# Up and down filter convolutions on the tensor engine regrouped into shared accumulation groups with half-array matmuls for the edge blocks

A Trainium2 kernel in raw Bass, reviewed for correctness before it was run.

## The reference

~~~python
import numpy as np
import jax
import jax.numpy as jnp
def _softmax(x, axis=-1):
    return jax.nn.softmax(x, axis=axis)
def _gelu(x):
    return jax.nn.gelu(x, approximate=True)
def _silu(x):
    return jax.nn.silu(x)
def _sigmoid(x):
    return jax.nn.sigmoid(x)
def _layernorm(x, axis=-1, eps=1e-05):
    m = jnp.mean(x, axis=axis, keepdims=True)
    v = jnp.var(x, axis=axis, keepdims=True)
    return (x - m) / jnp.sqrt(v + eps)
def _scatter_add(tgt, idx, src, axis=0):
    return tgt.at[idx].add(src)
def _segment_sum(src, seg, n):
    return jax.ops.segment_sum(src, seg, n)
kernel_name = 'mk_conv_attn_hybrid_d2_conv_nhwc128_r4_d35eea'
def setup_inputs(seed: int=0):
    np.random.seed(seed)
    _w = jnp.asarray
    def _rec_inputs():
        import jax
        import jax.numpy as jnp
        _gk = jax.random.key(seed)
        x = 0.0001032 + 1 * jax.random.normal(jax.random.fold_in(_gk, 1), (16, 32, 32, 32), jnp.float32)
        return x
    x = _rec_inputs()
    def _L0_conv_setup():
        import jax, jax.numpy as jnp
        import numpy as np
        IN_SIZE = 32
        OUT_SIZE = 32
        FILTER_SIZE = 6
        UP_FACTOR = 2
        DN_FACTOR = 2
        SLOPE = 0.2
        GAIN = float(np.sqrt(2.0))
        def _firwin_kaiser(numtaps, cutoff, width, fs):
            nyq = 0.5 * fs
            atten = 2.285 * (numtaps - 1) * np.pi * (width / nyq) + 7.95
            if atten > 50:
                beta = 0.1102 * (atten - 8.7)
            elif atten > 21:
                beta = 0.5842 * (atten - 21) ** 0.4 + 0.07886 * (atten - 21)
            else:
                beta = 0.0
            c = cutoff / nyq
            alpha = 0.5 * (numtaps - 1)
            m = np.arange(numtaps) - alpha
            h = c * np.sinc(c * m)
            h *= np.kaiser(numtaps, beta)
            h /= h.sum()
            return h.astype(np.float32)
        def _make_filter(size, factor):
            taps = FILTER_SIZE * factor
            f1d = _firwin_kaiser(taps, size / 2.0001, size, size)
            f2d = np.outer(f1d, f1d)[None, None]
            return jnp.asarray(f2d, dtype=jnp.float32)
        def _conv_same(x, f):
            k = f.shape[-1]
            pl = (k - 1) // 2
            pr = k - 1 - pl
            return jax.lax.conv_general_dilated(x, f, (1, 1), [(pl, pr), (pl, pr)])
        key = jax.random.key(seed)
        x = jax.random.normal(key, (16, 32, IN_SIZE, IN_SIZE), dtype=jnp.float32)
        bias = jnp.zeros((1, 32, 1, 1), dtype=jnp.float32)
        up_filter = _make_filter(IN_SIZE, UP_FACTOR)
        dn_filter = _make_filter(OUT_SIZE, DN_FACTOR)
        return {'x': x, 'bias': bias, 'up_filter': up_filter, 'dn_filter': dn_filter}
    _L0_conv_all = _L0_conv_setup()
    _L0_conv_in = {k: v for k, v in _L0_conv_all.items() if k in ('bias', 'up_filter', 'dn_filter')}
    del _L0_conv_all
    def _L1_attn_setup():
        import jax, jax.numpy as jnp
        import numpy as np
        B, S, D = (4, 1024, 32)
        key = jax.random.key(seed)
        kx, kq, kk, kv = jax.random.split(key, 4)
        x = jax.random.normal(kx, (B, S, D), dtype=jnp.float32)
        Wq = jax.random.normal(kq, (D, D), dtype=jnp.float32) * (1.0 / np.sqrt(D))
        Wk = jax.random.normal(kk, (D, D), dtype=jnp.float32) * (1.0 / np.sqrt(D))
        Wv = jax.random.normal(kv, (D, D), dtype=jnp.float32) * (1.0 / np.sqrt(D))
        return {'x': x, 'Wq': Wq, 'Wk': Wk, 'Wv': Wv}
    _L1_attn_all = _L1_attn_setup()
    _L1_attn_in = {k: v for k, v in _L1_attn_all.items() if k in ('Wq', 'Wk', 'Wv')}
    del _L1_attn_all
    def _L1_ffn_setup():
        import jax, jax.numpy as jnp
        import numpy as np
        B, S, D, E, H, O, K = (128, 512, 32, 16, 128, 32, 8)
        key = jax.random.key(seed)
        k0, k1, k2, k3 = jax.random.split(key, 4)
        x = jax.random.normal(k0, (B, S, D), dtype=jnp.float32)
        gate_w = jax.random.normal(k1, (E, D), dtype=jnp.float32) * (1.0 / np.sqrt(D))
        gate_b = jnp.zeros((E,), dtype=jnp.float32)
        weight1 = jax.random.uniform(k2, (E, D + 1, H), dtype=jnp.float32, minval=-1.0, maxval=1.0) * (1.0 / np.sqrt(D + 1))
        weight2 = jax.random.uniform(k3, (E, H + 1, O), dtype=jnp.float32, minval=-1.0, maxval=1.0) * (1.0 / np.sqrt(H + 1))
        return {'x': x, 'gate_w': gate_w, 'gate_b': gate_b, 'weight1': weight1, 'weight2': weight2}
    _L1_ffn_all = _L1_ffn_setup()
    _L1_ffn_in = {k: v for k, v in _L1_ffn_all.items() if k in ('gate_w', 'gate_b', 'weight1', 'weight2')}
    del _L1_ffn_all
    return {'x': x, 'L0_conv_bias': _L0_conv_in['bias'], 'L0_conv_up_filter': _L0_conv_in['up_filter'], 'L0_conv_dn_filter': _L0_conv_in['dn_filter'], 'L1_attn_Wq': _L1_attn_in['Wq'], 'L1_attn_Wk': _L1_attn_in['Wk'], 'L1_attn_Wv': _L1_attn_in['Wv'], 'L1_ffn_gate_w': _L1_ffn_in['gate_w'], 'L1_ffn_gate_b': _L1_ffn_in['gate_b'], 'L1_ffn_weight1': _L1_ffn_in['weight1'], 'L1_ffn_weight2': _L1_ffn_in['weight2']}
def reference(x, L0_conv_bias, L0_conv_up_filter, L0_conv_dn_filter, L1_attn_Wq, L1_attn_Wk, L1_attn_Wv, L1_ffn_gate_w, L1_ffn_gate_b, L1_ffn_weight1, L1_ffn_weight2):
    import jax
    import jax.numpy as jnp
    def _L0_conv_ref(x, bias, up_filter, dn_filter):
        import jax, jax.numpy as jnp
        import numpy as np
        IN_SIZE = 32
        OUT_SIZE = 32
        FILTER_SIZE = 6
        UP_FACTOR = 2
        DN_FACTOR = 2
        SLOPE = 0.2
        GAIN = float(np.sqrt(2.0))
        def _firwin_kaiser(numtaps, cutoff, width, fs):
            nyq = 0.5 * fs
            atten = 2.285 * (numtaps - 1) * np.pi * (width / nyq) + 7.95
            if atten > 50:
                beta = 0.1102 * (atten - 8.7)
            elif atten > 21:
                beta = 0.5842 * (atten - 21) ** 0.4 + 0.07886 * (atten - 21)
            else:
                beta = 0.0
            c = cutoff / nyq
            alpha = 0.5 * (numtaps - 1)
            m = np.arange(numtaps) - alpha
            h = c * np.sinc(c * m)
            h *= np.kaiser(numtaps, beta)
            h /= h.sum()
            return h.astype(np.float32)
        def _make_filter(size, factor):
            taps = FILTER_SIZE * factor
            f1d = _firwin_kaiser(taps, size / 2.0001, size, size)
            f2d = np.outer(f1d, f1d)[None, None]
            return jnp.asarray(f2d, dtype=jnp.float32)
        def _conv_same(x, f):
            k = f.shape[-1]
            pl = (k - 1) // 2
            pr = k - 1 - pl
            return jax.lax.conv_general_dilated(x, f, (1, 1), [(pl, pr), (pl, pr)])
        B, C, H, W = x.shape
        x = x + bias
        x = x.reshape(B * C, 1, H, W)
        x = jnp.repeat(jnp.repeat(x, UP_FACTOR, axis=2), UP_FACTOR, axis=3)
        x = _conv_same(x, up_filter)
        x = jax.nn.leaky_relu(x, negative_slope=SLOPE) * GAIN
        x = _conv_same(x, dn_filter)
        x = x[:, :, ::DN_FACTOR, ::DN_FACTOR]
        return x.reshape(B, C, OUT_SIZE, OUT_SIZE)
    def _L1_attn_ref(x, Wq, Wk, Wv):
        import jax, jax.numpy as jnp
        import numpy as np
        B, S, D = (4, 1024, 32)
        b, s, d = x.shape
        q = jnp.einsum('bsd,ed->bse', x, Wq)
        k = jnp.einsum('bsd,ed->bse', x, Wk)
        v = jnp.einsum('bsd,ed->bse', x, Wv)
        scores = jnp.einsum('bqd,bkd->bqk', q, k) / jnp.sqrt(jnp.float32(d))
        causal = jnp.tril(jnp.ones((s, s), dtype=bool))
        scores = jnp.where(causal, scores, jnp.float32(-jnp.inf))
        weights = jax.nn.softmax(scores.astype(jnp.float32), axis=-1)
        out = jnp.einsum('bqk,bkd->bqd', weights, v)
        return out
    def _L1_ffn_ref(x, gate_w, gate_b, weight1, weight2):
        import jax, jax.numpy as jnp
        import numpy as np
        B, S, D, E, H, O, K = (128, 512, 32, 16, 128, 32, 8)
        Bn, Sn, Dn = x.shape
        logits = jnp.einsum('bsd,ed->bse', x, gate_w) + gate_b
        probs = jax.nn.softmax(logits, axis=1)
        vals, idx = jax.lax.top_k(probs.transpose(0, 2, 1), K)
        topv = vals.transpose(0, 2, 1)
        topi = idx.transpose(0, 2, 1)
        flat_idx = topi.reshape(Bn, K * E)
        gathered = jnp.take_along_axis(x, flat_idx[:, :, None], axis=1)
        gathered = gathered.reshape(Bn, K, E, Dn)
        pooled = jnp.einsum('bked,bke->bed', gathered, topv)
        ones = jnp.ones((E, Bn, 1), dtype=x.dtype)
        h = jnp.concatenate([pooled.transpose(1, 0, 2), ones], axis=-1)
        h = jax.nn.gelu(jnp.einsum('ebd,edh->ebh', h, weight1), approximate=False)
        h = jnp.concatenate([h, ones], axis=-1)
        out = jnp.einsum('ebh,eho->ebo', h, weight2)
        out = out.transpose(1, 0, 2)
        weighted = jnp.einsum('beo,bke->bkeo', out, topv).reshape(Bn, K * E, O)
        outputs = jnp.zeros((Bn, Sn, O), dtype=x.dtype)
        outputs = outputs.at[jnp.arange(Bn)[:, None], flat_idx].add(weighted)
        return outputs
    def _gn(v, G=32, eps=1e-05):
        B_, H_, W_, C_ = v.shape
        g = v.reshape(B_, H_, W_, G, C_ // G)
        m = jnp.mean(g, axis=(1, 2, 4), keepdims=True)
        s = jnp.var(g, axis=(1, 2, 4), keepdims=True)
        return ((g - m) / jnp.sqrt(s + eps)).reshape(v.shape)
    def _ln_c(v, eps=1e-06):
        m = jnp.mean(v, axis=-1, keepdims=True)
        s = jnp.var(v, axis=-1, keepdims=True)
        return (v - m) / jnp.sqrt(s + eps)
    def _ln_t(v, eps=1e-05):
        m = jnp.mean(v, axis=-1, keepdims=True)
        s = jnp.var(v, axis=-1, keepdims=True)
        return (v - m) / jnp.sqrt(s + eps)
    def _to_tokens(v):
        B_, H_, W_, C_ = v.shape
        return v.reshape(B_, H_ * W_, C_)
    def _from_tokens(t, like):
        return t.reshape(like.shape)
    x = x + _L0_conv_ref(_gn(x), L0_conv_bias, L0_conv_up_filter, L0_conv_dn_filter)
    t = _to_tokens(x)
    t = t + _L1_attn_ref(_ln_t(t), L1_attn_Wq, L1_attn_Wk, L1_attn_Wv)
    t = t + _L1_ffn_ref(_ln_t(t), L1_ffn_gate_w, L1_ffn_gate_b, L1_ffn_weight1, L1_ffn_weight2)
    x = _from_tokens(t, x)
    return x
_drawn_inputs = setup_inputs
def setup_inputs(seed=0):
    import zlib
    import numpy as np
    out = dict(_drawn_inputs(seed))
    spreads = {'L0_conv_bias': (0.0, 0.1), 'L1_ffn_gate_b': (0.0, 0.1)}
    factors = {'L1_ffn_gate_w': 8.0, 'L1_ffn_weight1': 8.0, 'L1_ffn_weight2': 8.0}
    for name, (base, spread) in spreads.items():
        noise = np.random.default_rng([zlib.crc32(name.encode()), seed]).standard_normal(out[name].shape)
        drawn = base * np.exp(spread * noise) if base else spread * noise
        out[name] = jnp.asarray(drawn.astype(out[name].dtype))
    for name, factor in factors.items():
        out[name] = (out[name] * factor).astype(out[name].dtype)
    return out
~~~

## The kernel before

This version passed the check below.

Parts that the change does not touch are left out, as marked.

~~~python
from contextlib import ExitStack
import numpy as np
import concourse.bass as bass
from concourse import mybir
F32 = mybir.dt.float32
F16 = mybir.dt.float16
BF16 = mybir.dt.bfloat16
ALU = mybir.AluOpType
ACT = mybir.ActivationFunctionType
X = mybir.AxisListType.X
B, H, W, C = 16, 32, 32, 32
S = H * W
P = 128
R = P // C
JW = W // R
BC = H * JW
GB = 4
G = B // GB
KT = S // P
HB = KT // R
PIECES = ((0, BC), (BC, GB * BC))
TAPS = 12
NS = 7
SPAN = NS + R - 1
AROWS = 2 * NS + 1
TROW = 128
UP_AT, DN_AT = 58, 57
EW = 2 * W + 1
E_ = 16
HID = 128
GE = GB * E_
TOP = 8
LAST_PAIR = (G - 1, 1)
PARTS = ((0, B - GB), (B - GB, B))
POOL_LOW = (0, 2, 3)
SLOT = 1024
BANK = 512
NEG = -1.0e30
SLOPE, GAIN = 0.2, float(np.sqrt(2.0))
EPS = 1e-5
UP_SCALE = DOWN_SCALE = 64.0
PACK = [[8], [7, 1], [6, 2], [5, 3], [4]]
NU = len(PACK)
def packed(u):
    at, out = 0, []
    for n in PACK[u]:
        out.append((n, at))
        at += n * P
    return out
UCOLS = [sum(p) * P for p in PACK]
UOFF = [sum(UCOLS[:u]) for u in range(NU)]
PCOLS = sum(UCOLS)
PLACE = {KT - n: UOFF[u] + at for u in range(NU) for n, at in packed(u)}
C_ID, C_Q, C_QREP, C_MASK, C_AVG, C_BD, C_BDE, C_HALF, C_SUM, C_ROW, C_COLS = 0, 128, 256, 384, 512, 640, 644, 648, 650, 652, 653
def constants():
    q = np.zeros((C, C), np.float64)
    for i in range(C - 1):
        q[:i + 1, i] = 1.0 / np.sqrt((i + 1.0) * (i + 2.0))
        q[i + 1, i] = -(i + 1.0) / np.sqrt((i + 1.0) * (i + 2.0))
    t = np.zeros((P, C_COLS), np.float32)
    t[:, C_ID:C_ID + P] = np.eye(P)
    t[:, C_Q:C_Q + P] = np.kron(np.eye(R), q)
    t[:C, C_QREP:C_QREP + P] = np.tile(q, (1, R))
    t[:, C_MASK:C_MASK + P] = np.triu(np.full((P, P), NEG), 1)
    t[:, C_AVG:C_AVG + P] = np.tile(np.eye(C), (R, R)) / R
    t[:, C_BD:C_BD + GB] = np.kron(np.eye(GB), np.ones((C, 1)))
    t[:GE, C_BDE:C_BDE + GB] = np.kron(np.eye(GB), np.ones((E_, 1)))
    t[:, C_HALF:C_HALF + 2] = np.kron(np.eye(2), np.ones((2 * C, 1)))
    t[C - 1::C, C_SUM:C_SUM + 2] = np.kron(np.eye(2), np.ones((2, 1)))
    t[3 * C + 1, C_ROW] = -1.0
    return t
def batch(ahead, name, *more):
    return lambda t: (name, t + ahead) + more if 0 <= t + ahead < B else None
def group(late, name, *more):
    return lambda t: (name, (t - late) // GB) + more if (t - late) % GB == 0 and 0 <= t - late < B else None
def once(step, name, n):
    return lambda t: (name, n) if t == step else None
FIRST = [("xT", 0), ("gn_mean", 0), ("gn_var", 0), ("U", 0), ("normalise", 0), ("image", 0), ("UU", 0), ("image_low", 0)]
STEP = [batch(4, "up"), once(-3, "xT", 2), batch(2, "z_rstd"), batch(1, "score", 0), batch(0, "prob", 1),
        once(-1, "image", 1), group(7, "select"), group(5, "mean", 1), batch(-1, "low", 4), batch(1, "score", 2),
        batch(0, "low", 0), once(-2, "gn_var", 1), group(6, "logit_max"), group(6, "logit_exp"), group(5, "dev", 1),
# ... lines 82 to 87 left out
        once(-2, "small", 2), once(13, "w1", 0), once(-2, "gn_var", 2), once(0, "gn_mean", 3), group(4, "dev", 0),
        once(1, "normalise", 2), batch(1, "shift"), batch(0, "prob", 4), once(-5, "xT", 1), batch(4, "y_split"),
        once(18, "w1", 2), batch(3, "tok"), group(2, "proj", 0), batch(2, "yQ"), group(4, "proj", 1),
        once(5, "image_low", 3), group(5, "logits"), once(14, "w1", 1), group(7, "pool"), once(2, "image", 2),
        batch(1, "prob", 0)]
LAST = [("hidden", 0), ("dev", G - 1, 1), ("uT", G - 1), ("experts", 0), ("logits", G - 1), ("logit_max", G - 1), ("logit_exp", G - 1),
        ("turned", 0), ("select", G - 1), ("route", G - 1), ("scatter", 1), ("wT", G - 1), ("pool", G - 1), ("scatter", 2), ("hidden", 1),
        ("scatter", 0), ("experts", 1), ("turned", 1), ("scatter", G - 1)]
def schedule():
    events = list(FIRST)
    for t in range(-6, B + 4):
        for event in STEP:
            e = event(t)
            if e is not None and e not in LAST:
                events.append(e)
    return events + LAST
EVENTS = schedule()
ON_A = ("xT", "small", "dnT", "gn_mean", "gn_var", "proj", "score", "uT", "shift", "down", "wT", "pool", "yQ",
        "experts", "turned", "scatter")
ON_B = ("up", "prob", "logits", "pv", "tok", "zK", "zV", "hidden")
A = {e: n for n, e in enumerate(e for e in EVENTS if e[0] in ON_A)}
BU = {e: n for n, e in enumerate(e for e in EVENTS if e[0] in ON_B)}
BANKS = 4
ONE_BANK = ("gn_mean", "gn_var", "dnT", "shift", "down", "wT", "pool", "experts", "turned", "tok", "zK", "zV", "hidden")
def place(units):
    bank, user, out = 0, [None] * BANKS, {}
    for n, e in enumerate(units):
        size = 1 if e[0] in ONE_BANK or (e[0] in ("score", "prob") and e[2] == NU - 1) else 2
        if bank + size > BANKS:
            bank = 0
# ... lines 118 to 120 left out
        bank = (bank + size) % BANKS
    return out
def nth(*event):
    return [e for e in EVENTS if e[0] == event[0]].index(event) + 1
PLACES = {**place(A), **place(BU)}
LOWS = [(n, i) for n in range(B) for i in range(NU)]
def pool_takes(n, i):
    return i in POOL_LOW and n < B - 1
def hybrid_kernel(nc, x, bias, up_filter, dn_filter, Wq, Wk, Wv, gate_w, gate_b, weight1, weight2, out):
    def by_token(v):
        return v.rearrange("b h w c -> b (h w) c").rearrange("(g b) (a p r) c -> g p b a (r c)", g=G, a=2, r=R)
    x_tokens, out_tokens = by_token(x), by_token(out)
    cst_dram = nc.inline_tensor(constants(), name="shape_constants").ap()
    tables = nc.dram_tensor("filter_tables", (2, AROWS, TROW), F32, kind="Internal").ap()
    with ExitStack() as ctx:
        def sb(name, shape, dt=F32):
            return ctx.enter_context(nc.sbuf_tensor(name, shape, dt))
        def sem(name):
            return ctx.enter_context(nc.semaphore(name))
# ... lines 140 to 156 left out
        UU = sb("UU", [P, 2, SPAN, 2, 2 * W], F16)
        D = sb("D", [P, NS, C])
        D_parts = sb("D_parts", [P, 2, NS, C], F16)
        DD = sb("DD", [P, 2, SPAN, R, C], F16)
        y32 = sb("y32", [P, SLOT])
        y = sb("y", [P, 2, SLOT])
        positive = sb("positive", [P, SLOT])
        tF = sb("tF", [P, SLOT])
        sq_z = sb("sq_z", [P, BC])
        centred = sb("centred", [P, BC])
        zss = sb("zss", [P, KT])
        zrstd = sb("zrstd", [P, KT])
# ... lines 169 to 184 left out
        urstd = sb("urstd", [P, 2 * KT])
        sq_u = sb("sq_u", [P, 2 * BC])
        u = sb("u", [P, KT, P])
        lg = sb("lg", [GE, S])
# ... lines 189 to 208 left out
        BB = sb("BB", [P, 4, C], F16)
# ... lines 210 to 215 left out
        def early_part(rows, at, n, a):
            return early[0:rows, at:at + a * n].rearrange("p (a t) -> p a t", a=a)
        upE = early_part(P, 0, EW, AROWS)
        upD = early_part(P, 1024, 2 * W, AROWS)
        dnE = early_part(C, 2048, 2 * W, AROWS)
        U = early[:, 3072:3072 + NS * P].rearrange("p (m q t) -> p m q t", m=NS, q=2)
        U_parts = early[:, 4096:4096 + NS * P].bitcast(F16).rearrange("p (i m q t) -> p i m q t", i=2, m=NS, q=2)
        img = [[xin[:, i, :].bitcast(F16)[:, SLOT * j:SLOT * j + SLOT] for j in range(2)] for i in range(2)]
        y_parts = [[y[:, i, :].bitcast(F16)[:, SLOT * j:SLOT * j + SLOT] for j in range(2)] for i in range(2)]
        yflat = y[:, :, :].rearrange("p i n -> p (i n)")
        w1_sb = yflat[0:3 * C + 2].rearrange("p (e h) -> p e h", e=E_)
        w1_parts = positive[:, :].bitcast(F16)[0:3 * C + 2].rearrange("p (e h) -> p e h", e=E_)
        w2_sb = xin[:, 0, 0:E_ * C].rearrange("p (e c) -> p e c", e=E_)
        psA = ctx.enter_context(nc.psum_tensor("psA", [P, BANKS * BANK], F32))
        psB = ctx.enter_context(nc.psum_tensor("psB", [P, BANKS * BANK], F32))
        def slot(e):
            bank, size, _ = PLACES[e]
            return (psA if e in A else psB)[:, BANK * bank:BANK * (bank + size)]
        x_loaded = [sem(f"x_loaded{g}") for g in range(G)]
        cst_loaded = sem("cst_loaded")
# ... lines 236 to 279 left out
        def by_pairs(v, i):
            return v[:, 2 * BC * i:2 * BC * (i + 1)].rearrange("p (b k c) -> p b k c", b=2, k=KT)
        def per_token(v):
            return v.rearrange("p (b k) -> p b k", b=2).unsqueeze(3).broadcast_to([P, 2, KT, C])
        def pair_of_u(i):
            return u[:, :, 2 * C * i:2 * C * (i + 1)].rearrange("p k (b c) -> p b k c", b=2)
        def low_part(queue, engine, n, i):
            N, o = UCOLS[i], UOFF[i]
            queue.wait_ge(b_drained, BU["prob", n, i] + 1)
            return engine.tensor_tensor(Pp[:, n % 2, 1, o:o + N], e32[:, (NU * n + i) % 3, 0:N], Pp[:, n % 2, 0, o:o + N], ALU.subtract)
        def low_count(n, i):
            mine = [m for m in LOWS[:NU * n + i + 1] if pool_takes(*m) == pool_takes(n, i)]
            return (low_by_pool if pool_takes(n, i) else low_by_dve), len(mine)
        block = ctx.enter_context(nc.Block())
        @block.sync
# ... lines 295 to 324 left out
        def _(pool):
            nc.gpsimd.memset(pads[:, :, :], 0.0).then_inc(pads_zero, 1)
            nc.gpsimd.memset(dnrow[:, :], 0.0).then_inc(pads_zero, 1)
            nc.gpsimd.memset(power[:, :], -0.5).then_inc(power_ready, 1)
            nc.gpsimd.memset(UU[:, :, :, :, :], 0.0).then_inc(fills_ready, 1)
            nc.gpsimd.memset(DD[:, :, :, :, :], 0.0).then_inc(fills_ready, 1)
            nc.gpsimd.memset(z32[:, :, :], 1.0).then_inc(fills_ready, 1)
            nc.gpsimd.memset(M4[:, :, :, :], 0.0).then_inc(fills_ready, 1)
            nc.gpsimd.memset(pooled[:, :, :], 1.0).then_inc(fills_ready, 1)
            pool.wait_ge(power_ready, 1)
            def inverse_root(v, n):
                return nc.gpsimd.tensor_tensor(v, v, power[:, 0:1].broadcast_to([P, n]), ALU.pow)
            def image_input(g):
                for i, (lo, hi) in enumerate(PIECES):
# ... lines 339 to 374 left out
        def _(act):
# ... lines 376 to 383 left out
            up_src = bass.AP(tensor=tables.tensor, offset=0, ap=[[2, C], [TROW, AROWS], [1, EW]])
            dn_src = bass.AP(tensor=tables.tensor, offset=AROWS * TROW, ap=[[2, C], [TROW, AROWS], [1, 2 * W]])
            for b in range(R):
                act.dma_start(upE[C * b:C * b + C, :, :], up_src).then_inc(toeplitz_loaded, 16)
            act.dma_start(dnE[:, :, :], dn_src).then_inc(dn_toeplitz_loaded, 16)
            for e in EVENTS:
# ... lines 390 to 392 left out
                if name == "image":
                    if n >= 2:
                        act.wait_ge(b_filled, BU["up", GB * (n - 1) - 1] + 1)
                    for i, (lo, hi) in enumerate(PIECES):
                        act.wait_ge(xin_sum, 2 * n + 1 + i)
                        nc.scalar.activation(img[n % 2][0][:, lo:hi], x_all[:, n, lo:hi], ACT.Copy).then_inc(xin_high, 1)
# ... lines 399 to 403 left out
                elif name == "tok":
                    g, b = n // GB, n % GB
                    nc.scalar.activation(t2_all[:, g, BC * b:BC * b + BC], slot(e)[:, 0:BC], ACT.Copy)
                    if n >= 1:
                        act.wait_ge(z_var, n)
                    nc.scalar.activation(sq_z[:, :], slot(e)[:, BC:2 * BC], ACT.Square).then_inc(z_squared, 1)
                    if n >= 1:
                        act.wait_ge(z_split, n)
                    nc.scalar.activation(centred[:, :], slot(e)[:, BC:2 * BC], ACT.Copy).then_inc(b_drained, 1)
                elif name == "zK":
                    src = slot(e).bitcast(F16)[:, 0:S].rearrange("p (a r q) -> p a r q", a=2, r=R)
# ... lines 415 to 422 left out
                elif name == "prob":
# ... lines 424 to 426 left out
                    N = UCOLS[e[2]]
# ... lines 428 to 452 left out
        def _(dve):
# ... lines 454 to 458 left out
            def blocks(n, m, like, first=C_BD):
                return cst[0:like, first:first + n].unsqueeze(2).broadcast_to([like, n, m])
            dve.wait_ge(filters_loaded, 48)
            nc.vector.tensor_copy(pads[:, 1, DN_AT:DN_AT + TAPS], dnrow[:, ::-1]).then_inc(dn_reversed, 1)
# ... lines 463 to 466 left out
            for e in EVENTS:
                name, n = e[0], e[1]
                if e in A and name not in ("yQ", "scatter"):
                    dve.wait_ge(a_filled, A[e] + 1)
                s = slot(e) if e in A else None
                if name == "xT":
                    nc.vector.tensor_copy(xF_all[:, n, :], s).then_inc(a_drained, 1)
                    dve.wait_ge(a_drained, A[e] + 1)
                    for b in range(GB):
                        link(nc.vector.bn_stats(stats[:, :], xF_all[:, n, BC * b:BC * b + BC]))
                        ins = nc.vector.bn_aggr(mv[:, n, b, :], stats[:, :])
                        if b < GB - 1:
# ... lines 479 to 487 left out
                elif name == "normalise":
                    dve.wait_ge(g_rstd, nth("gn_var", n))
                    for b in range(GB):
                        r = slice(BC * b, BC * b + BC)
                        ins = nc.vector.tensor_scalar(x_all[:, n, r], xF_all[:, n, r], gmean[:, n, b:b + 1], grstd[:, n, b:b + 1],
                                                      ALU.subtract, ALU.mult)
                        if b in (0, GB - 1):
                            ins.then_inc(xn_ready, 1)
                elif name == "U":
                    dve.wait_ge(toeplitz_loaded, 16 * R)
                    link(nc.vector.tensor_tensor(upD, upE[:, :, 0:2 * W], upE[:, :, 1:2 * W + 1], ALU.add))
                    nc.vector.tensor_tensor(U[:, :, 0, :], upD[:, 1:2 * NS:2, :], upD[:, 2:2 * NS + 1:2, :], ALU.add).then_inc(U_ready, 1)
                    nc.vector.tensor_tensor(U[:, :, 1, :], upD[:, 0:2 * NS - 1:2, :], upD[:, 1:2 * NS:2, :], ALU.add).then_inc(U_ready, 1)
                    dve.wait_ge(U_ready, 2)
                    high, low = U_parts[:, 0, :, :, :], U_parts[:, 1, :, :, :]
                    nc.vector.tensor_scalar(high, U, UP_SCALE, None, ALU.mult).then_inc(U_split, 1)
                    dve.wait_ge(U_split, 1)
                    nc.vector.scalar_tensor_tensor(out=low, in0=U, scalar=UP_SCALE, in1=high, op0=ALU.mult, op1=ALU.subtract).then_inc(U_split, 1)
                elif name == "UU":
                    dve.wait_ge(fills_ready, 5)
                    dve.wait_ge(U_split, 2)
                    for r in range(R):
                        q = slice(C * r, C * r + C)
                        nc.vector.tensor_copy(UU[q, :, R - 1 - r:R - 1 - r + NS, :, :].rearrange("p i m q t -> p i (m q t)"),
                                              U_parts[q, :, :, :, :].rearrange("p i m q t -> p i (m q t)")).then_inc(UU_ready, 1)
                elif name == "image_low":
                    for i, (lo, hi) in enumerate(PIECES):
                        dve.wait_ge(xin_high, 2 * n + 1 + i)
                        nc.vector.tensor_tensor(img[n % 2][1][:, lo:hi], x_all[:, n, lo:hi], img[n % 2][0][:, lo:hi],
                                                ALU.subtract).then_inc(xin_ready, 1)
                elif name == "small" and n == 0:
                    link(nc.vector.tensor_copy(wvT[:, :], s[0:C, 0:C]))
                    link(nc.vector.tensor_copy(A_sb[:, :], s[0:C, P:P + C]))
                    nc.vector.tensor_tensor(gateT[:, :, :], s[:, BANK:BANK + E_].unsqueeze(1).broadcast_to([P, GB, E_]),
                                            blocks(GB, E_, P), ALU.mult).then_inc(a_drained, 1)
                elif name == "small" and n == 1:
                    link(nc.vector.tensor_copy(T1[:, :, :], s[0:C, 0:C].unsqueeze(1).broadcast_to([C, R, C])))
                    link(nc.vector.tensor_copy(V2[:, 2 * C:2 * C + 2], cst[:, C_SUM:C_SUM + 2]))
# ... lines 526 to 532 left out
                elif name == "dnT":
                    link(nc.vector.tensor_copy(D[:, :, :], s[:, 0:NS * C].rearrange("p (m c) -> p m c", m=NS)))
                    link(nc.vector.tensor_scalar(D_parts[:, 0, :, :], D[:, :, :], DOWN_SCALE, None, ALU.mult))
                    link(nc.vector.scalar_tensor_tensor(out=D_parts[:, 1, :, :], in0=D[:, :, :], scalar=DOWN_SCALE, in1=D_parts[:, 0, :, :],
                                                        op0=ALU.mult, op1=ALU.subtract))
                    for r in range(R):
                        ins = nc.vector.tensor_copy(DD[:, :, r:r + NS, r, :], D_parts[:, :, :, :])
                    ins.then_inc(a_drained, 1)
                elif name == "y_split":
                    high, low = y_parts[n % 2]
                    dve.wait_ge(y_leaked, n + 1)
                    if n >= 2:
# ... lines 545 to 548 left out
                elif name == "down":
                    b = n % GB
                    nc.vector.scalar_tensor_tensor(out=tF[:, BC * b:BC * b + BC], in0=s[:, 0:BC], scalar=GAIN / DOWN_SCALE,
                                                   in1=xF_all[:, n // GB, BC * b:BC * b + BC], op0=ALU.mult, op1=ALU.add).then_inc(a_drained, 1)
                elif name == "z_rstd":
                    dve.wait_ge(z_squared, n + 1)
# ... lines 555 to 571 left out
                elif name == "score":
                    for k, (m, at) in enumerate(packed(e[2])):
                        ins = nc.vector.tensor_reduce(negmax[:, n % 2, m - 1:m], s[:, at:at + P * m], X, ALU.max, negate=True)
                    ins.then_inc(a_drained, 1)
                elif name == "minus_max":
# ... lines 577 to 579 left out
                    nc.vector.tensor_tensor(M4[:, :, 2:4, C - 1], v, M4[:, :, 0:2, C - 1], ALU.subtract).then_inc(max_ready, 1)
                elif name == "shift":
                    v = yQ[:, n % 3, :]
                    nc.vector.tensor_tensor(v, v, s.bitcast(F16)[:, 0:S], ALU.add).then_inc(a_drained, 1)
                elif name == "low" and not pool_takes(*e[1:]):
                    low_part(dve, nc.vector, n, e[2]).then_inc(low_by_dve, 1)
                elif name == "proj":
# ... lines 587 to 591 left out
                elif name == "mean":
                    dve.wait_ge(a_drained, A["proj", n, e[2]] + 1)
                    dve.wait_ge(b_drained, BU["tok", GB * n + 2 * e[2] + 1] + 1)
                    v = t2_all[:, n, 2 * BC * e[2]:2 * BC * (e[2] + 1)]
                    link(nc.vector.tensor_tensor(v, v, att[:, 2 * BC * e[2]:2 * BC * (e[2] + 1)], ALU.add))
                    link(nc.vector.tensor_reduce(nmean[:, e[2], :], v.rearrange("p (n c) -> p n c", c=C), X, ALU.add))
                    nc.vector.tensor_scalar(nmean[:, e[2], :], nmean[:, e[2], :], -1.0 / C, None, ALU.mult).then_inc(t2_mean, 1)
# ... lines 599 to 640 left out
                elif name == "wT":
                    nc.vector.tensor_copy(wT[:, :, :].rearrange("p k n -> p (k n)"), s[:, 0:KT * GE]).then_inc(a_drained, 1)
                elif name == "pool":
                    for b in range(GB):
                        ins = nc.vector.tensor_copy(pooled32[:, :, b], s[C * b:C * b + C, E_ * b:E_ * b + E_])
                    ins.then_inc(a_drained, 1)
                    dve.wait_ge(a_drained, A["pool", n] + 1)
                    v = pooled[:, :, GB * n:GB * n + GB]
                    link(nc.vector.tensor_copy(v[0:C], pooled32[:, :, :]))
                    nc.vector.tensor_copy(v[2 * C:3 * C], pooled32[:, :, :]).then_inc(pooled_split, 1)
                    nc.vector.tensor_tensor(v[C:2 * C], pooled32[:, :, :], v[0:C], ALU.subtract).then_inc(pooled_split, 1)
                elif name == "experts":
                    first, last = PARTS[n]
                    if n == 0:
                        dve.wait_ge(w2bias_loaded, 16)
                    nc.vector.tensor_tensor(o2[:, first:last, :], s[0:C, E_ * first:E_ * last].rearrange("p (b e) -> p b e", e=E_),
                                            w2bias[:, :].unsqueeze(1).broadcast_to([C, last - first, E_]), ALU.add).then_inc(a_drained, 1)
                elif name == "turned":
                    groups = range(PARTS[n][0] // GB, PARTS[n][1] // GB)
                    for g in groups:
                        ins = nc.vector.tensor_tensor(obd[:, g, :, :], s[0:GE, C * g:C * g + C].unsqueeze(1).broadcast_to([GE, GB, C]),
                                                      blocks(GB, C, GE, C_BDE), ALU.mult)
                    ins.then_inc(a_drained, 1)
                elif name == "scatter":
                    for a in range(2):
                        tiles = slice(R * a, R * (a + 1))
                        if a == 0:
                            dve.wait_ge(half_filled, nth("scatter", n))
                        else:
                            dve.wait_ge(a_filled, A[e] + 1)
                        ins = nc.vector.tensor_tensor(x_all[:, n, :].rearrange("p (b k c) -> p k b c", b=GB, k=KT)[:, tiles],
                                                      s.rearrange("p (k b c) -> p k b c", b=GB, k=KT)[:, tiles],
                                                      t2_all[:, n, :].rearrange("p (b k c) -> p k b c", b=GB, k=KT)[:, tiles], ALU.add)
                        ins.then_inc(a_drained if a else half_ready, 1)
        @block.tensor
        def _(pe):
            def by_tile(v):
                w = v.rearrange("p (a q r) -> p a r q", a=2, r=R)
                return lambda k: w[:, k // R, k % R, :]
            def turn(s, src, idn, n=P):
                for k in range(KT):
                    ins = nc.tensor.transpose(s[:, n * k:n * k + n], src(k), idn)
                return ins
            def within(v, shift):
                return v.rearrange("p (h j) -> p h j", j=JW)[:, :, max(0, shift):JW + min(0, shift)]
            def convolve(out_cols, matrices):
                for i, (m, v, shift) in enumerate(sorted(matrices, key=lambda a: a[2] != 0)):
                    ins = nc.tensor.matmul(within(out_cols, -shift), m, within(v, shift), start=i == 0, stop=i == len(matrices) - 1)
                return ins
            def image_cols(n, k):
                at = BC * (n % GB) + P * k
                return tF[:, at:at + P]
            def pieces(first, last):
                cuts = [first] + [c for c in (BANK,) if first < c < last] + [last]
                return list(zip(cuts, cuts[1:]))
            pe.wait_ge(cst_loaded, 16)
            for e in EVENTS:
                name, n = e[0], e[1]
                if (e in A or e in BU) and PLACES[e][2] is not None:
                    pe.wait_ge(a_drained if e in A else b_drained, PLACES[e][2] + 1)
                s = slot(e) if e in A or e in BU else None
                if name == "xT":
                    pe.wait_ge(x_loaded[n], 16)
                    ins = turn(s, lambda k: x_all[:, n, P * k:P * k + P], ident)
                elif name == "gn_mean":
                    pe.wait_ge(stats_ready, nth("xT", n))
                    ins = nc.tensor.matmul(s[:, 0:GB], cst[:, C_AVG:C_AVG + P], mv[:, n, :, 0], start=True, stop=True)
                elif name == "gn_var":
                    pe.wait_ge(a_drained, A["gn_mean", n] + 1)
                    ins = nc.tensor.matmul(s[:, 0:GB], cst[:, C_AVG:C_AVG + P], gvar[:, n, :], start=True, stop=True)
                elif name == "small" and n == 0:
                    pe.wait_ge(proj_loaded, 16 * 11)
                    nc.tensor.matmul(s[0:C, 0:C], wv_sb[:, :], ident[0:C, 0:C], start=True, stop=True)
                    nc.tensor.matmul(s[0:C, P:P + C], wq_sb[:, :], wk_sb[:, :], start=True, stop=True)
                    ins = nc.tensor.matmul(s[:, BANK:BANK + E_], gw_sb[:, :, :], ident[0:E_, 0:E_], start=True, stop=True)
                elif name == "small" and n == 1:
                    pe.wait_ge(a_drained, A["small", 0] + 1)
                    nc.tensor.matmul(s[0:C, 0:C], A_sb[:, :], cst[0:C, C_Q:C_Q + C], start=True, stop=True)
                    ins = nc.tensor.matmul(s[:, BANK:BANK + C], cst[0:C, C_QREP:C_QREP + P], wvT[:, :], start=True, stop=True)
                elif name == "small":
                    pe.wait_ge(a_drained, A["small", 1] + 1)
                    ins = nc.tensor.matmul(s[:, 0:C], T1[:, :, :], cst[0:C, C_Q:C_Q + C], start=True, stop=True)
                elif name == "dnT":
                    pe.wait_ge(dn_toeplitz_loaded, 16)
                    rows = dnE.rearrange("p a t -> p (a t)")
                    for m in range(NS):
                        ins = nc.tensor.matmul(s[:, C * m:C * m + C], rows[:, 2 * W * (2 * m + 1):2 * W * (2 * m + 3)], ident[0:C, 0:C],
                                               start=True, stop=True)
                elif name == "up":
                    if n % GB <= 1:
                        pe.wait_ge(xin_ready, 2 * (n // GB) + 1 + n % GB)
                    if n == 0:
                        pe.wait_ge(UU_ready, R)
                    parts = [v[:, BC * (n % GB):BC * (n % GB) + BC] for v in img[n // GB % 2]]
                    for t in range(R):
                        ins = convolve(s[:, BC * t:BC * t + BC],
                                       [(UU[:, i, R * k - t + NS - 1, :, :], parts[j], k) for k in (-1, 0, 1) if 0 <= R * k - t + NS - 1 < SPAN
                                        for i, j in ((0, 0), (0, 1), (1, 0))])
                elif name == "down":
                    pe.wait_ge(y_ready, n + 1)
                    if n == 0:
                        pe.wait_ge(a_drained, A["dnT", 0] + 1)
                    ins = convolve(s[:, 0:BC], [(DD[:, i, R * k + t + 3, :, :], y_parts[n % 2][j][:, BC * t:BC * t + BC], k) for k in (-1, 0, 1)
                                                for t in range(R) if 0 <= R * k + t + 3 < SPAN for i, j in ((0, 0), (0, 1), (1, 0))])
                elif name == "tok":
                    pe.wait_ge(a_drained, A["down", n] + 1)
                    for k in range(HB):
                        nc.tensor.transpose(s[:, P * k:P * k + P], image_cols(n, k), ident)
                    for k in range(HB):
                        ins = nc.tensor.matmul(s[:, BC + P * k:BC + P * k + P], image_cols(n, k), cst[:, C_Q:C_Q + P], start=True, stop=True)
                elif name == "zK":
                    pe.wait_ge(z4_ready, n + 1)
                    if n == 0:
                        pe.wait_ge(masks_ready, 3)
                    ins = turn(s.bitcast(F16), lambda k: z4[:, n % 2, k, :, :], ident_h[:, :])
                elif name == "zV":
                    ins = turn(s.bitcast(F16), lambda k: zK[0:2 * C, n % 3, P * k:P * k + P], ident_h[0:2 * C, 0:2 * C], 2 * C)
                elif name == "yQ":
                    pe.wait_ge(b_drained, BU["zK", n] + 1)
                    if n == 0:
                        pe.wait_ge(a_drained, A["small", 2] + 1)
                    for i in range(2):
                        ins = nc.tensor.matmul(s[:, BANK * i:BANK * i + BANK], BB[:, :, :], zK[:, n % 3, BANK * i:BANK * i + BANK], start=True, stop=True)
                elif name == "score":
                    if e[2] == 0:
                        pe.wait_ge(a_drained, A["yQ", n] + 1)
                    for m, at in packed(e[2]):
                        for lo, hi in pieces(at, at + P * m):
                            diagonal = hi == at + P * m
                            ins = nc.tensor.matmul(s[:, lo:hi], yQ[:, n % 3, P * (m - 1):P * m], zK[:, n % 3, lo - at:hi - at],
                                                   start=True, stop=not diagonal)
                            if diagonal:
                                ins = nc.tensor.matmul(s[:, hi - P:hi], ident_b[:, :], mask_b[:, :], start=False, stop=True)
                elif name == "shift":
                    pe.wait_ge(max_ready, n + 1)
                    ins = turn(s.bitcast(F16), lambda k: M4[:, k, :, :], ident_h[:, :])
                elif name == "prob":
                    if e[2] == 0:
                        pe.wait_ge(a_drained, A["shift", n] + 1)
                    for m, at in packed(e[2]):
                        j = KT - m
                        for lo, hi in pieces(at, at + P * m):
                            diagonal = lo == at
                            ins = nc.tensor.matmul(s[:, lo:hi], zK[:, n % 3, P * j:P * j + P], yQ[:, n % 3, P * j + lo - at:P * j + hi - at],
                                                   start=True, stop=not diagonal)
                            if diagonal:
                                ins = nc.tensor.matmul(s[:, lo:lo + P], mask_b[:, :], ident_b[:, :], start=False, stop=True)
                elif name == "pv":
                    pe.wait_ge(b_drained, BU["zV", n] + 1)
                    waited = set()
                    for j in range(KT):
# ... lines 792 to 795 left out
                        for i in range(2):
# ... lines 797 to 800 left out
                            N = BANK * (i + 1) - q
                            o = PLACE[j] + q - P * j
                            for part in range(2):
                                ins = nc.tensor.matmul(s[0:2 * C, q:q + N], zV[:, n % 3, j, :], Pp[:, n % 2, part, o:o + N],
                                                       start=j == 0 and part == 0, stop=j == last and part == 1)
                elif name == "proj":
                    pe.wait_ge(b_drained, BU["pv", GB * n + 2 * e[2] + 1] + 1)
                    tile = by_tile(oT[:, e[2], :])
                    for k in range(KT):
                        ins = nc.tensor.matmul(s[:, P * k:P * k + 2 * C + 2], tile(k), V2[:, :], start=True, stop=True)
                elif name == "uT":
                    pe.wait_ge(u_ready, 2 * n + 2)
                    ins = turn(s, lambda k: u[:, k, :], ident)
                elif name == "logits":
                    pe.wait_ge(a_drained, A["uT", n] + 1)
                    for i in range(2):
                        ins = nc.tensor.matmul(s[0:GE, BANK * i:BANK * i + BANK], gateT[:, :, :], uT[:, BANK * i:BANK * i + BANK], start=True, stop=True)
                elif name == "wT":
                    pe.wait_ge(route_ready, n + 1)
                    ins = turn(s, by_tile(xF_all[0:GE, n, :]), ident[0:GE, 0:GE], GE)
                elif name == "pool":
                    pe.wait_ge(a_drained, A["wT", n] + 1)
                    for k in range(KT):
                        ins = nc.tensor.matmul(s[:, 0:GE], u[:, k, :], wT[:, k, :], start=k == 0, stop=k == KT - 1)
                elif name == "hidden":
                    first, last = PARTS[n]
# ... lines 827 to 829 left out
                    for x_ in range(E_):
                        ins = nc.tensor.matmul(s[:, B * x_ + first:B * x_ + last], w1_parts[:, x_, :], pooled[:, x_, first:last], start=True, stop=True)
                elif name == "experts":
                    first, last = PARTS[n]
                    pe.wait_ge(b_drained, BU["hidden", n] + 1)
                    sv = s[0:C, 0:B * E_].rearrange("p (b e) -> p e b", b=B)[:, :, first:last]
                    for x_ in range(E_):
                        ins = nc.tensor.matmul(sv[:, x_, :], w2_sb[:, x_, :], hid[:, x_, first:last], start=True, stop=True)
                elif name == "turned":
                    pe.wait_ge(a_drained, A["experts", n] + 1)
                    for g in range(PARTS[n][0] // GB, PARTS[n][1] // GB):
                        ins = nc.tensor.transpose(s[0:GE, C * g:C * g + C], o2[:, GB * g:GB * g + GB, :], ident[0:C, 0:C])
                elif name == "scatter":
                    pe.wait_ge(a_drained, A["turned", n // (G - 1)] + 1)
                    tile = by_tile(xF_all[0:GE, n, :])
                    for k in range(KT):
                        ins = nc.tensor.matmul(s[:, P * k:P * k + P], tile(k), obd[:, n, :, :], start=True, stop=True)
                        if k == R - 1:
                            ins.then_inc(half_filled, 1)
# ... lines 849 to 851 left out
_INS = ['x', 'L0_conv_bias', 'L0_conv_up_filter', 'L0_conv_dn_filter', 'L1_attn_Wq', 'L1_attn_Wk', 'L1_attn_Wv',
        'L1_ffn_gate_w', 'L1_ffn_gate_b', 'L1_ffn_weight1', 'L1_ffn_weight2']
_OUTS = [((16, 32, 32, 32), 'float32')]
def kernel(**inputs):
# ... lines 856 to 858 left out
    from concourse.bass_utils import run_bass_kernel_spmd as _run
    nc = _bacc.Bacc("TRN2", target_bir_lowering=False, num_devices=1)
    arrays, args = {}, []
    for name in _INS:
        a = _np.ascontiguousarray(inputs[name])
        arrays[f"in_{name}_dram"] = a
        args.append(nc.dram_tensor(f"in_{name}_dram", a.shape, _mybir.dt.from_np(a.dtype), kind="ExternalInput").ap())
    for i, (shape, dtype) in enumerate(_OUTS):
        dt = _mybir.dt.from_np(_np.dtype(dtype))
        args.append(nc.dram_tensor(f"out_{i}_dram", shape, dt, kind="ExternalOutput").ap())
    hybrid_kernel(nc, *args)
    r = _run(nc, [arrays], core_ids=[0])
    return r.results[0]["out_0_dram"]
~~~

## The change

The two Toeplitz convolutions each issue matmuls whose matrices, for some neighbour shifts, are zero over half the contraction rows (up) or half the output columns (down). The change splits off those four blocks and runs only the non-zero half of each, on partitions 0-63 or 64-127. They are issued in pairs on opposite halves of the array, so that the two members of a pair can overlap. To interleave pieces of different output phases, accumulation is opened once per PSUM bank, and later pieces add to it or write for the first time through the cleared written-bits.

~~~diff
--- before.py
+++ after.py
@@ -32,8 +32,10 @@
 TOP = 8
 LAST_PAIR = (G - 1, 1)
 PARTS = ((0, B - GB), (B - GB, B))
 POOL_LOW = (0, 2, 3)
+PRODUCTS = ((0, 0), (0, 1), (1, 0))
+LOW, HIGH = slice(0, P // 2), slice(P // 2, P)
 SLOT = 1024
 BANK = 512
 NEG = -1.0e30
 SLOPE, GAIN = 0.2, float(np.sqrt(2.0))
@@ -682,12 +684,10 @@
                     ins = nc.tensor.transpose(s[:, n * k:n * k + n], src(k), idn)
                 return ins
             def within(v, shift):
                 return v.rearrange("p (h j) -> p h j", j=JW)[:, :, max(0, shift):JW + min(0, shift)]
-            def convolve(out_cols, matrices):
-                for i, (m, v, shift) in enumerate(sorted(matrices, key=lambda a: a[2] != 0)):
-                    ins = nc.tensor.matmul(within(out_cols, -shift), m, within(v, shift), start=i == 0, stop=i == len(matrices) - 1)
-                return ins
+            def partial(out_cols, m, v, shift, start=False, stop=False):
+                return nc.tensor.matmul(within(out_cols, -shift), m, within(v, shift), start=start, stop=stop, skip_group_check=True)
             def image_cols(n, k):
                 at = BC * (n % GB) + P * k
                 return tF[:, at:at + P]
             def pieces(first, last):
@@ -731,18 +731,30 @@
                         pe.wait_ge(xin_ready, 2 * (n // GB) + 1 + n % GB)
                     if n == 0:
                         pe.wait_ge(UU_ready, R)
                     parts = [v[:, BC * (n % GB):BC * (n % GB) + BC] for v in img[n // GB % 2]]
-                    for t in range(R):
-                        ins = convolve(s[:, BC * t:BC * t + BC],
-                                       [(UU[:, i, R * k - t + NS - 1, :, :], parts[j], k) for k in (-1, 0, 1) if 0 <= R * k - t + NS - 1 < SPAN
-                                        for i, j in ((0, 0), (0, 1), (1, 0))])
+                    for t, k in ((0, 0), (0, -1), (1, 0), (2, 0), (3, 0), (3, 1)):
+                        for i, j in PRODUCTS:
+                            partial(s[:, BC * t:BC * t + BC], UU[:, i, R * k - t + NS - 1, :, :], parts[j], k,
+                                    start=t % 2 == 0 and k == 0 and (i, j) == (0, 0))
+                    for i, j in PRODUCTS:
+                        for pair in (((1, -1, HIGH), (2, 1, LOW)), ((1, 1, LOW), (2, -1, HIGH))):
+                            for t, k, half in pair:
+                                ins = partial(s[:, BC * t:BC * t + BC], UU[half, i, R * k - t + NS - 1, :, :], parts[j][half], k,
+                                              stop=(i, j) == PRODUCTS[-1])
                 elif name == "down":
                     pe.wait_ge(y_ready, n + 1)
                     if n == 0:
                         pe.wait_ge(a_drained, A["dnT", 0] + 1)
-                    ins = convolve(s[:, 0:BC], [(DD[:, i, R * k + t + 3, :, :], y_parts[n % 2][j][:, BC * t:BC * t + BC], k) for k in (-1, 0, 1)
-                                                for t in range(R) if 0 <= R * k + t + 3 < SPAN for i, j in ((0, 0), (0, 1), (1, 0))])
+                    for t, k in ((0, 0), (1, 0), (2, 0), (3, 0), (0, 1), (3, -1)):
+                        for i, j in PRODUCTS:
+                            partial(s[:, 0:BC], DD[:, i, R * k + t + 3, :, :], y_parts[n % 2][j][:, BC * t:BC * t + BC], k,
+                                    start=(t, k, i, j) == (0, 0, 0, 0))
+                    for i, j in PRODUCTS:
+                        for pair in (((2, -1, LOW), (1, 1, HIGH)), ((1, -1, LOW), (2, 1, HIGH))):
+                            for t, k, half in pair:
+                                ins = partial(s[half, 0:BC], DD[:, i, R * k + t + 3, half.start // C:half.stop // C, :],
+                                              y_parts[n % 2][j][:, BC * t:BC * t + BC], k, stop=(i, j) == PRODUCTS[-1])
                 elif name == "tok":
                     pe.wait_ge(a_drained, A["down", n] + 1)
                     for k in range(HB):
                         nc.tensor.transpose(s[:, P * k:P * k + P], image_cols(n, k), ident)
~~~

## The check

The check is the build for the chip, then a run in the instruction-level simulator with its race detector on. The run must end, and the outputs must be finite and agree with the reference within bounds. The ways it can end:

A. it passes
B. a data race: two accesses to the same memory (SBUF, PSUM or DRAM) that nothing orders, a PSUM bank conflict among them
C. a semaphore race: a wait that different increments can meet, or an increment or clear that is not ordered with a wait and can change what the wait sees
D. deadlock or hang: instructions wait on each other for ever, whether the build finds the cycle, the simulator stops, or the run times out
E. NaN or inf turns up in an output or on the way
F. wrong values: finite, but they differ from the reference by more than the check allows
G. a read of memory that was never written or still holds another tile's data, or an access out of bounds
H. the build refuses the kernel: no space, an operand or instruction that the hardware rules do not allow, or a check of the builder such as low-precision accumulation
I. the chip stops the program with an error

## The review, before the run

**Dropped half-blocks, up.** `UU` holds tap `m` at index `R-1-r+m`, so index `R*k-t+6` selects `m = 4k+r-t+3`, non-zero only for 0..6.
- t=1, k=-1 needs r>=2, and t=2, k=-1 needs r=3. Both lie in HIGH.
- t=1, k=1 needs r=0, and t=2, k=1 needs r<=1. Both lie in LOW.
- (0,-1) uses r=1..3 and (3,1) uses r=0..2, so both stay full height.

The old filter `0 <= R*k - t + NS - 1 < SPAN` admits ten (t,k) pairs. The new lists hold six full and four half pairs, the same ten.

**Dropped half-blocks, down.** `DD[:, :, r:r+NS, r, :]` gives `m = 4k+t+3-r`.
- k=-1: t=1 reaches r=0 and t=2 reaches r<=1 (LOW); t=3 reaches r<=2 (full).
- k=1: t=0 reaches r>=1 (full); t=1 reaches r>=2 and t=2 reaches r=3 (HIGH).

The slice `half.start // C:half.stop // C` gives r 0:2 or 2:4. That is 64 columns, matching `s[half, 0:BC]`. No term is lost or doubled.

**Written-bits, up.** The slot is two whole banks. t=0 and t=1 share the first, t=2 and t=3 the second.
- `start=t % 2 == 0 and k == 0 and (i, j) == (0, 0)` fires at (0,0) and (2,0), the first matmul issued in each bank.
- The Trainium skill's PSUM page says that a starting matmul clears the bits of the whole 2 KiB bank over the quadrants it writes; here that is all four.
- (1,0) and (3,0) therefore find clear bits and overwrite all 256 columns, since k=0 leaves `within` unsliced. Every shifted or half-height piece comes later and adds.
- A second start in the same bank while a phase there still had pieces to add, as at (3,0) in the second bank, would have lost sums; there is none.

**Written-bits, down.** One start at `(0, 0, 0, 0)` covers 128 partitions by 256 columns, so every later piece adds.

**Stops.** The final product sets stop on t=1 (first bank) and t=2 (second bank), and on both partition halves for down. t=0 and t=3 get no stop of their own, and some banks get two. `skip_group_check=True` is there for that pattern, and the skill gives stop no hardware effect.

**Row tiles in one bank.** In up the order is HIGH/bank 0, LOW/bank 1, LOW/bank 0, HIGH/bank 1, repeated.
- Neighbours on opposite row halves always target different banks.
- Two uses of one bank from opposite halves have a matmul between them. It either occupies the second one's rows or, by program order, delays its start behind same-row work.
- The skill's TensorE page says matmuls start and finish in program order.
- Down uses column tiles on disjoint partitions of one bank, which may overlap.

**Semaphores.** `ins` is the last matmul issued in both branches, so the fill increment still follows all the work in program order. The waits on `xin_ready`, `UU_ready`, `y_ready` and `PLACES[e][2]` are unchanged, and no increment is added or removed.

**Reuse in flight.** The same image, `y_parts`, `UU` and `DD` buffers are read, under the same completion increments. No extra buffer appears.

**Operands.**
- `UU[half, ...]` and `parts[j][half]` start at the same partition, 0 or 64, with 64 rows each.
- Down outputs start at 0 or 64 with M=64.
- K=64 and M=64 already occur at position 0 (`zV`, `pv`). Position 64 is new and no tile position is passed, so the builder must derive it from the operands.
- `P` is defined before `LOW` and `HIGH`.

**Uninitialised reads.** `UU` and `DD` are zero-filled before the taps are copied. The halves read are subsets of what was read before.

**Numerics.** Only the fp32 summation order changes, and the removed terms were exact zeros.

**Least trust.** The half-array pairs in up deserve it. They rest on derived tile positions, and on the tool accepting opposite row tiles in one bank with only program order between them.

A 77%, B 7%, C 1%, D 1%, E 2%, F 4%, G 1%, H 6%, I 1%

Forecast: A.

## The result

The version failed with a data race.

~~~text
PsumBankConflict: PSUM bank conflict (core 0): PE WRITE(psB) and the earlier PE WRITE(psB) both use PSUM bank 4, partitions 0-31, and nothing orders them: the earlier instruction is PE instruction #45 and engine PE is only synchronized with PE instructions through #10. PSUM collision: two Tensor Engine matmuls from different row tiles (stationary operands at SBUF partitions 64 and 0, tiling mode 64x128) write the same PSUM bank quadrant (partitions 0-127 and 0-127) without ordering. The PE array runs different row tiles of one tiling mode concurrently; on trn2 this is NRT error 1004 (PSUM_COLLISION) at 4 or more fp32 columns per matmul and silently wrong sums at 1-2 columns. Order the two with a semaphore wait, or put them on different banks. (neuron-cc's scheduler fences such pairs, in a pass concourse does not run; Tile serializes the accesses to each PSUM bank.)
Prior Instruction I-2273 :  PE Matmult out=[dt.float32@psB_set+257:[[2048, 128], [8, 32], [1, 7]]] in=[dt.float16@xin_set+262144:[[4096, 64], [8, 32], [1, 7]], dt.float16@UU_set+163968:[[2560, 64], [1, 128]]] start_tensor_calc=False stop_tensor_calc=False tile_size=(64, 128) tile_position=(64, 0) 
Current Instruction I-2275 :  PE Matmult out=[dt.float32@psB_set+256:[[2048, 128], [8, 32], [1, 7]]] in=[dt.float16@xin_set+1:[[4096, 64], [8, 32], [1, 7]], dt.float16@UU_set+1152:[[2560, 64], [1, 128]]] start_tensor_calc=False stop_tensor_calc=False tile_size=(64, 128) tile_position=(0, 0) 
~~~

## The repair

A later version passed the same check. Against the failing version:

~~~diff
--- before.py
+++ after.py
@@ -679,18 +679,22 @@
             def by_tile(v):
                 w = v.rearrange("p (a q r) -> p a r q", a=2, r=R)
                 return lambda k: w[:, k // R, k % R, :]
             def turn(s, src, idn, n=P):
                 for k in range(KT):
                     ins = nc.tensor.transpose(s[:, n * k:n * k + n], src(k), idn)
                 return ins
             def within(v, shift):
                 return v.rearrange("p (h j) -> p h j", j=JW)[:, :, max(0, shift):JW + min(0, shift)]
+            def convolve(out_cols, matrices):
+                for i, (m, v, shift) in enumerate(sorted(matrices, key=lambda a: a[2] != 0)):
+                    ins = nc.tensor.matmul(within(out_cols, -shift), m, within(v, shift), start=i == 0, stop=i == len(matrices) - 1)
+                return ins
             def partial(out_cols, m, v, shift, start=False, stop=False):
                 return nc.tensor.matmul(within(out_cols, -shift), m, within(v, shift), start=start, stop=stop, skip_group_check=True)
             def image_cols(n, k):
                 at = BC * (n % GB) + P * k
                 return tF[:, at:at + P]
             def pieces(first, last):
                 cuts = [first] + [c for c in (BANK,) if first < c < last] + [last]
                 return list(zip(cuts, cuts[1:]))
             pe.wait_ge(cst_loaded, 16)
@@ -726,27 +730,22 @@
                     for m in range(NS):
                         ins = nc.tensor.matmul(s[:, C * m:C * m + C], rows[:, 2 * W * (2 * m + 1):2 * W * (2 * m + 3)], ident[0:C, 0:C],
                                                start=True, stop=True)
                 elif name == "up":
                     if n % GB <= 1:
                         pe.wait_ge(xin_ready, 2 * (n // GB) + 1 + n % GB)
                     if n == 0:
                         pe.wait_ge(UU_ready, R)
                     parts = [v[:, BC * (n % GB):BC * (n % GB) + BC] for v in img[n // GB % 2]]
-                    for t, k in ((0, 0), (0, -1), (1, 0), (2, 0), (3, 0), (3, 1)):
-                        for i, j in PRODUCTS:
-                            partial(s[:, BC * t:BC * t + BC], UU[:, i, R * k - t + NS - 1, :, :], parts[j], k,
-                                    start=t % 2 == 0 and k == 0 and (i, j) == (0, 0))
-                    for i, j in PRODUCTS:
-                        for pair in (((1, -1, HIGH), (2, 1, LOW)), ((1, 1, LOW), (2, -1, HIGH))):
-                            for t, k, half in pair:
-                                ins = partial(s[:, BC * t:BC * t + BC], UU[half, i, R * k - t + NS - 1, :, :], parts[j][half], k,
-                                              stop=(i, j) == PRODUCTS[-1])
+                    for t in range(R):
+                        ins = convolve(s[:, BC * t:BC * t + BC],
+                                       [(UU[:, i, R * k - t + NS - 1, :, :], parts[j], k) for k in (-1, 0, 1) if 0 <= R * k - t + NS - 1 < SPAN
+                                        for i, j in ((0, 0), (0, 1), (1, 0))])
                 elif name == "down":
                     pe.wait_ge(y_ready, n + 1)
                     if n == 0:
                         pe.wait_ge(a_drained, A["dnT", 0] + 1)
                     for t, k in ((0, 0), (1, 0), (2, 0), (3, 0), (0, 1), (3, -1)):
                         for i, j in PRODUCTS:
                             partial(s[:, 0:BC], DD[:, i, R * k + t + 3, :, :], y_parts[n % 2][j][:, BC * t:BC * t + BC], k,
                                     start=(t, k, i, j) == (0, 0, 0, 0))
                     for i, j in PRODUCTS:
~~~

## Which parts matter

Each of these was run through the same check:

- only the part of the repair at lines 688 to 688 (from `def partial(out_cols, m, v, shift, start=False, stop=False):`) of the failing version: failed with a data race, as before

## Why

**The fault.** In the `up` branch the four half-height blocks are issued by

`for pair in (((1, -1, HIGH), (2, 1, LOW)), ((1, 1, LOW), (2, -1, HIGH))):`

Each one reads `UU[half, ...]` and `parts[j][half]`. HIGH therefore becomes a 64-row tile at position 64 of the array, and LOW a 64-row tile at position 0. A half contraction still writes all 128 output partitions.

Output phase `t=1` gets one block from HIGH and one from LOW. Both go to the same 256 columns, so to the same bank. Phase `t=2` has the same shape in the second bank.

**The message, decoded.**
- I-2273 writes `psB_set+257`. The column block starts at 256, which is `t=1`, and the extra 1 is `within(out_cols, -shift)` with `k=-1`. Its moving operand at 262144 is 64 rows of 4096, so partition 64. Its `UU` operand at 163968 is 64*2560 + 128, so index 1 = `4*(-1)-1+6` with `i=0`. This is `(1, -1, HIGH)`.
- I-2275 writes `psB_set+256`, again `t=1`. Its moving operand starts at element 1 of partition 0, so `k=1`. Its `UU` operand at 1152 is index 9 = `4-1+6`. This is `(1, 1, LOW)`, also of product (0, 0).

By code order the instruction between them is `(2, 1, LOW)`, which writes the other bank. Each reported matmul streams 32*7 = 224 columns. They use different row tiles of the mode 64x128, one bank and all four quadrants.

The only thing that orders the two is their place in the tensor engine's stream. The checker does not count that as ordering between row tiles. It says the engine "is only synchronized with PE instructions through #10", while the earlier write is #45. No wait stands inside the loop, so the pair is unordered. `skip_group_check=True` concerns accumulation groups and orders nothing.

**The repair.** It replaces the whole matmul body of the `up` branch with the old loop over `convolve`. Every `up` matmul again contracts over 128 partitions, so no second row tile exists to collide with. This removes the hazard rather than hiding it, and it gives up the half-height pieces in `up`. The added `convolve` definition only serves that loop. Put back alone, it left the data race, as the partial run shows. The `up` body without the definition was not run; `convolve` would then be undefined.

`partial` and the half blocks of `down` stay, and the repaired version passes. The `down` halves split output partitions, not contraction rows. They are column tiles writing `s[half, 0:BC]`, with opposite halves in disjoint quadrants. The shared start flag used in `down` also survives.

The repair also restores one accumulation group per phase in `up`. The message names no accumulation group, and nothing isolates that part.

**Smaller repairs, not run.** The six full-height `up` pieces could stay, with the four split blocks run at full height through `partial`. The tool also names a semaphore wait or different banks. For the banks option, the two `t=1` blocks would need separate banks and a later sum, because both add into the same columns.

**Not settled.** The check stopped at this pair, so nothing shows whether later pairs or other faults, such as wrong values in `up`, would have followed.

## On a chip

It may: the Trainium skill's PSUM page reports, as measured, that two TensorE writes from different row tiles of one tiling mode into one bank and quadrant raise error 1004 at four or more fp32 columns per matmul, and these write 224. Whether the matmul that sits between the two on rows 0-63 would in fact keep them apart in time on silicon is not shown; no semaphore guarantees it.

## The review in hindsight

The review chose A with B at 7%, although its "Least trust" line named exactly this place. The step that went wrong is: "Two uses of one bank from opposite halves have a matmul between them. It either occupies the second one's rows or, by program order, delays its start behind same-row work."

That is a timing argument used as an ordering. It leaned on matmuls starting and finishing in program order, but such matmuls may still overlap when they sit in different row tiles. The Trainium skill's PSUM page says that different row tiles cannot access one bank at the same time, and that software must synchronise them.

The test before any run was short. List the (bank, row half) of the four blocks in the `pair` tuple: `t=1` appears with HIGH and with LOW, and so does `t=2`. Then look for a wait between the two; the loop contains none.

The review was right on the terms covered by the half-blocks in `down` and on the column tiles there writing disjoint partitions: that branch survives in the version that passes. The repaired version returns `up` to full height, so its half-block algebra was never tested.

## What to carry to other kernels

When a matmul is split along its contraction rows to use part of the array, list for each PSUM bank and quadrant which row tiles write it. Unless they are put on separate banks, two different row tiles of one tiling mode that write one bank and quadrant need a wait or an explicit drain between them; their order in the instruction stream, even with another matmul between them, was not accepted as ordering. Splitting along the output columns at partition 64, a quadrant boundary, instead puts opposite halves in disjoint quadrants, and that form passed this check within one bank.
